# A change to a kernel

A Trainium2 kernel in raw Bass. Each change is traced through the code before it is run; then its result is given, and at the end why.

## The inputs

The reference program's inputs, by name, type and shape:

~~~text
L0_attn_x: float32 [1, 4096, 256]
L0_attn_ln_gamma: float32 [256]
L0_attn_ln_beta: float32 [256]
L0_attn_W_up: float32 [256, 256]
L0_attn_b_up: float32 [256]
L0_attn_conv_w: float32 [128, 1, 3]
L0_attn_conv_b: float32 [128]
L0_attn_W_delta: float32 [128, 128]
L0_attn_b_delta: float32 [128]
L0_attn_W_B: float32 [128, 64]
L0_attn_W_C: float32 [128, 64]
L0_attn_A_log: float32 [128, 64]
L0_attn_D: float32 [128]
L0_attn_W_down: float32 [128, 256]
L0_attn_b_down: float32 [256]
L0_ffn_gate: float32 [256, 8]
L0_ffn_experts_w1: float32 [8, 256, 1024]
L0_ffn_experts_w2: float32 [8, 1024, 256]
L0_ffn_experts_w3: float32 [8, 256, 1024]
~~~

## The kernel

This version passes the check below. Parts that the changes do not touch are left out, as marked.

~~~python
from contextlib import ExitStack
import numpy as np
import concourse.bass as bass
from concourse import mybir
P = 128
T, D, E, I, N = 4096, 256, 8, 1024, 64
NT = T // P
CH = 512
NC = T // CH
TC = CH // P
PAIRS = P // 2
QUADS = PAIRS // 4
SLOT = 256
SH = SLOT // P
TILES = 2 * T // SLOT + E
KS = I // P
WROW = 2 * 2 * P + D
ROW = D + 2
BODY = 2
BODIES = NC // BODY
AHEAD = BODY
LATE = AHEAD
ITS = BODY * PAIRS
BT = TILES // BODIES
PADS = 2 * SH
FULL = 2 * T // SLOT
TR = 4
H_RING, P_RING, A_RING, B_RING = 8, 16, 2, 2
YH_RING = 6
EPS = 1e-5
F32, F32R, I32, U32 = mybir.dt.float32, mybir.dt.float32r, mybir.dt.int32, mybir.dt.uint32
ALU, ACT, AX = mybir.AluOpType, mybir.ActivationFunctionType, mybir.AxisListType
ds = bass.ds
assert TILES % BODIES == 0 and BT % 2 == 0
def body_turns():
    turns = []
    for i in range(BT):
        for k in range(KS):
            if k == TR:
                turns.append(("rows", i + 1, 0))
            turns.append(("step", i, k))
    for j in range(BODY):
        for n, kind in enumerate(("delta", "b", "c")):
            turns.insert(HALF_TURNS * j + 14 + 3 * n, (kind, j, 0))
    return turns
HALF_TURNS = (BT * (KS + 1) + 3 * BODY) // BODY
TURNS = body_turns()
FIRST_SCAN = dict(conv=11, tanh=15, silu=16, log=20, clip=20, b=24, c=28, split=23, store=34)
def body_order():
    order, done, late = [], 0, None
    for s in range(ITS):
        order.append(("mult", s, 0))
        if late is not None:
# ... lines 54 to 57 left out
        late = None
        if done < (s + 1) * len(TURNS) // ITS:
            order.append(("turn", done, 0))
            late = done if TURNS[done][0] == "step" else None
            done += 1
        for name, parts in (("conv", 3), ("silu", 3), ("clip", 1), ("log", 2), ("split", 9), ("store", 1)):
            at = s % PAIRS - FIRST_SCAN[name]
            if 0 <= at < parts:
                order.append((name, s // PAIRS, at))
    return order + [("gate", late, 0), ("hid", late, 0)]
def mamba_and_experts(nc, x, gam, bet, w_up, b_up, conv_w, conv_b, w_dl, b_dl, w_b2, w_c2, a_log,
                      dvec, w_dn, b_dn, gate, w_all, c_ident, c_upper, c_pick, c_win, c_first,
                      c_start, c_token, out):
    with ExitStack() as ctx:
        def sb(name, shape, dt=F32):
            return ctx.enter_context(nc.sbuf_tensor(name, shape, dt))
        def sem(name):
            return ctx.enter_context(nc.semaphore(name))
        x_sorted = nc.dram_tensor("x_sorted", [(TILES + 2) * SLOT, ROW], F32).ap()
        results = nc.dram_tensor("results", [2 * T + PADS * P, D], F32).ap()
        parts_d = nc.dram_tensor("parts_d", [4, P, T], F32).ap()
        tails_d = nc.dram_tensor("tails_d", [P, 2, T], F32).ap()
# ... lines 80 to 85 left out
        arena = sb("arena", [P, (H_RING + P_RING + A_RING + B_RING) * CH])
        stack = sb("stack", [P, 2, 4, CH], F32R)
        pick = sb("pick", [P, QUADS, P], F32R)
        tails = sb("tails", [P, 2, CH])
        carry = sb("carry", [P, PAIRS])
        a_neg = sb("a_neg", [P, PAIRS])
        xg = sb("xg", [P, SH, D])
        goal = sb("goal", [P, BT, SH, 2])
# ... lines 94 to 127 left out
        def small(k, n=NT * E):
            return ring[:, 16 + k // 2, (k % 2) * 256:(k % 2) * 256 + n]
        def stage(k, name):
            at = dict(cv=0, dlt=0, hilo3=0, thl=1, ud=1, thr=2, sr=2, u=3, hilo2=3, ex=4, hilo0=4, ln=5, hilo1=5,
                      wm=6, du=6)[name]
            return spare[:, at, :] if k == LATE else ring[:, 7 * k + at, :]
        def of_chunk(rep, c, at):
            return rep[:, :, :].rearrange("p c t -> p (c t)")[:, ds(c * (CH + 2) + at, CH)]
        def rows_of(slot):
            return ring[:, slot:slot + 2, :].rearrange("p a t -> p (a t)").rearrange("p (n c) -> p n c", c=D)
        banks = [ctx.enter_context(nc.psum_tensor(f"bank{i}", [P, 512], F32)) for i in range(8)]
        dl_bank, du_bank, y_bank = banks[0:2], banks[2:4], banks[4]
        gu_bank, o_bank = banks[5:7], banks[7]
        u_banks = ((banks[0], banks[2], banks[3]), (banks[1], banks[2], banks[3]),
                   [gu_bank[TURNS.index((kind, 0, 0)) % 2] for kind in ("delta", "b", "c")])
        rows_bank = gu_bank[TURNS.index(("rows", BT, 0)) % 2]
        s_x = [sem(f"s_x{i}") for i in range(4)]
        s_first = sem("s_first")
# ... lines 146 to 152 left out
        s_partd = [sem(f"s_partd{k}") for k in range(AHEAD + 1)]
        s_stack = [sem("s_stack0"), sem("s_stack1")]
        s_tails, s_sel, s_exp, s_bm, s_scan = (sem(k) for k in ("s_tails", "s_sel", "s_exp", "s_bm", "s_scan"))
        s_carry, s_cnow, s_hc, s_red, s_gt2, s_gated = (sem(k) for k in ("s_carry", "s_cnow", "s_hc", "s_red", "s_gt2", "s_gated"))
        s_dn, s_add, s_bias = (sem(k) for k in ("s_dn", "s_add", "s_bias"))
# ... lines 158 to 165 left out
        ORDER = body_order()
        CONSTS = 20
        KD = 7
        STORES = 16 * 6
        def ge(eng, s, b, per_body, n):
            if isinstance(b, int) and b * per_body + n <= 0:
                return
            eng.wait_ge(s, b * per_body + n)
        def bodies(eng, body):
            body(0, ORDER)
            with eng.Fori(1, BODIES - 1) as b:
                body(b, ORDER)
            body(BODIES - 1, [o for o in ORDER if o[0] not in FIRST_SCAN
                              and not (o[0] == "turn" and TURNS[o[1]][0] in ("delta", "b", "c"))])
        def begun(b):
            return not isinstance(b, int) or b > 0
        def coming(b, j):
            return b * BODY + AHEAD + j
        def in_pairs(eng, step):
            for c in range(2):
                step(c, c)
            with eng.Fori(1, NC // 2 - 1) as p:
                for k in range(2):
                    step(2 * p + k, k)
            for c in range(NC - 2, NC):
                step(c, c % 2)
        def after(eng, s, n):
            if not isinstance(n, int) or n > 0:
                eng.wait_ge(s, n)
        def half_of(c, k):
            return c // 2 if isinstance(c, int) else (c - k) // 2
        block = ctx.enter_context(nc.Block())
        @block.sync
        def _(sp):
# ... lines 200 to 217 left out
            def store_parts(c, k):
                sp.wait_ge(s_dlt, (c + 1) * KD)
                for n in range(4):
                    sp.dma_start(parts_d[n, :, ds(c * CH, CH)], stage(k, f"hilo{n}")).then_inc(s_partd[k], 16)
                sp.dma_start(tails_d[:, 0, ds(c * CH, CH)], stage(k, "sr")).then_inc(s_partd[k], 16)
                sp.dma_start(tails_d[:, 1, ds(c * CH, CH)], stage(k, "ud")).then_inc(s_partd[k], 16)
            for c in range(AHEAD):
                store_parts(c, c)
            def load_stack(b, k):
                if isinstance(b, int) and b == 0:
                    sp.wait_ge(s_partd[k], STORES)
                else:
                    sp.wait_ge(s_partd[LATE], STORES * (BODY * (b - 1) + k + 1))
                for n in range(4):
                    sp.dma_start(stack[32 * n:32 * n + 32, k, :, :].bitcast(F32),
                                 parts_d[n, :, ds((b * BODY + k) * CH, CH)].rearrange("(g c) t -> c g t", c=32)
                                 ).then_inc(s_stack[k], 16)
            def body(b, order):
                ge(sp, s_sel, b, ITS, -PAIRS)
                load_stack(b, 0)
                for kind, i, r in order:
                    if kind == "scan" and i == 8:
                        ge(sp, s_sel, b, ITS, 0)
                        load_stack(b, 1)
                    if kind == "scan" and i % PAIRS == 16:
                        k = i // PAIRS
                        ge(sp, s_add, b, 2 * BODY, 2 * k)
                        sp.dma_start(tails[:, :, :], tails_d[:, :, ds((b * BODY + k) * CH, CH)]).then_inc(s_tails, 16)
                    if kind == "store":
                        store_parts(coming(b, i), LATE)
                    if kind == "turn" and TURNS[i][0] == "step" and TURNS[i][2] == 0:
                        i = TURNS[i][1]
                        row = sp.value_load(row_i[0:1, ds(b * BT + i, 1)], min_val=0, max_val=(E - 1) * KS)
# ... lines 251 to 265 left out
            def load_rows(c, k):
                after(sp, s_fin, c - 1)
                sp.dma_start(rows_of(6 * k), results[ds(c * CH, CH), :].rearrange("(n p) c -> p n c", p=P)).then_inc(s_ld[k], 16)
                sp.dma_start(rows_of(6 * k + 2), results[ds(c * CH + T, CH), :].rearrange("(n p) c -> p n c", p=P)).then_inc(s_ld[k], 16)
                sp.dma_start(rows_of(6 * k + 4), x[0, ds(c * CH, CH), :].rearrange("(n p) c -> p n c", p=P)).then_inc(s_ld[k], 16)
            load_rows(0, 0)
            load_rows(1, 1)
            def store_out(c, k):
                sp.wait_ge(s_fin, c + 1)
                sp.dma_start(out[0, ds(c * CH, CH), :].rearrange("(n p) c -> p n c", p=P), rows_of(16 + 2 * k)).then_inc(s_st[k], 16)
                if not (isinstance(c, int) and c + 2 >= NC):
                    load_rows(c + 2, k)
            in_pairs(sp, store_out)
# ... lines 279 to 281 left out
        def _(pool):
# ... lines 283 to 295 left out
            def scatter_results(i):
                for s in range(SH):
                    pool.indirect_dma_start(results, bass.IndirectOffsetOnAxis(goal[:, i % BT, s, 0:1].bitcast(U32), 0),
                                            o_sb[:, s, :], None).then_inc(s_res, 16)
            def body(b, order):
                due = None
                for kind, s, r in order:
                    if kind == "turn" and TURNS[s][0] == "step" and TURNS[s][2] == 2 and (TURNS[s][1] > 0 or begun(b)):
                        due = TURNS[s][1] - 1
                    if kind == "scan":
                        k = s // PAIRS
                        if s % PAIRS == 0:
                            ge(pool, s_hc, b, ITS, s)
                            pool.tensor_copy(c_now[:, :], of_chunk(c_rep, b * BODY + k, 2)).then_inc(s_cnow, 1)
                            ge(pool, s_cnow, b, BODY, k + 1)
                        if s % PAIRS == 32:
                            rows = xn[:, ds((b * BODY + k) * TC, TC), 0:D]
                            pool.tensor_tensor(rows, rows, bdn[:, :].unsqueeze(1).broadcast_to([P, TC, D]), ALU.add
                                               ).then_inc(s_bias, 1)
                        ge(pool, s_scan, b, ITS, s + 1)
                        ge(pool, s_red, b, ITS // 4, (s - P_RING) // 4 + 1)
                        if due is not None:
                            ge(pool, s_oev, b, BT, due + 1)
# ... lines 319 to 326 left out
            def add_choices(c, k):
                pool.wait_ge(s_ld[k], 48 * (half_of(c, k) + 1))
                pool.tensor_tensor(rows_of(6 * k), rows_of(6 * k), rows_of(6 * k + 2), ALU.add).then_inc(s_f, 1)
            in_pairs(pool, add_choices)
        @block.scalar
        def _(act):
# ... lines 333 to 364 left out
            def tanhs(c, k):
                act.activation(stage(k, "thl"), stage(k, "cv"), ACT.Tanh)
                act.activation(stage(k, "thr"), b_rep[:, ds(c * CH, CH)], ACT.Tanh).then_inc(s_tanh, 1)
            def softplus(c, k, part):
                if part == 0:
                    act.wait_ge(s_dp, c + 1)
                    act.activation(stage(k, "ex"), u_banks[k][0][:, :], ACT.Abs, bias=vec[:, 10:11]).then_inc(s_sp, 1)
                elif part == 1:
                    act.wait_ge(s_sp, 3 * c + 1)
                    act.activation(stage(k, "ex"), stage(k, "ex"), ACT.Exp, scale=-1.0).then_inc(s_sp, 1)
                else:
                    act.wait_ge(s_sp, 3 * c + 2)
                    act.activation(stage(k, "ln"), stage(k, "ex"), ACT.Ln, bias=1.0).then_inc(s_sp, 1)
            def wait_for_b_or_c(c, m):
                act.wait_ge(s_bc, 2 * c + m + 1)
                if m == 0:
                    act.wait_ge(s_ud, 2 * c + 1)
            def evict_b_or_c(c, k, m):
                if m == 0:
                    act.activation(b_rep[:, ds(c * CH, CH)], u_banks[k][1][:, :], ACT.Copy).then_inc(s_bcev, 1)
                else:
                    act.activation(of_chunk(c_rep, c, 2), u_banks[k][2][:, :], ACT.Copy).then_inc(s_bcev, 1)
# ... lines 387 to 397 left out
            def load_rows(b, i):
                ge(act, s_tr, b, BT, i)
                first_row = b * (BT * SLOT) + i * SLOT
                ge(act, s_res, b, 16 * SH * BT, 16 * SH * (i - BT + 1))
                act.dma_start(xg[:, :, :], x_sorted[ds(first_row, SLOT), 0:D].rearrange("(s p) c -> p s c", p=P)
                              ).then_inc(s_xg, 16)
                act.dma_start(goal[:, i % BT, :, :], x_sorted[ds(first_row, SLOT), D:ROW].rearrange("(s p) c -> p s c", p=P)
                              ).then_inc(s_xg, 16)
            def evict_rows(b, i, bank):
                ge(act, s_tr, b, BT, i + 1)
                act.activation(xgT[:, i % 2, :, :].rearrange("p h t -> p (h t)"), bank[:, :], ACT.Copy).then_inc(s_xgT, 1)
            act.wait_ge(s_scat, 16 * 2 * NT)
            load_rows(0, 0)
            evict_rows(0, 0, rows_bank)
            load_rows(0, 1)
            def evict_out(b, i):
                ge(act, s_o, b, BT * KS, KS * (i + 1))
                ge(act, s_res, b, 16 * SH * BT, 16 * SH * i)
                for s in range(SH):
                    ins = act.activation(o_sb[:, s, :], o_bank[:, s * D:(s + 1) * D], ACT.Identity,
                                         scale=goal[:, i % BT, s, 1:2])
                ins.then_inc(s_oev, 1)
            def save_carry(b, q):
                ge(act, s_scan, b, ITS, 4 * q + 4)
                r, k = (4 * q) % H_RING, q % QUADS
                act.activation(carry[:, 4 * k:4 * k + 4], h_ring[:, r:r + 4, CH - 1], ACT.Copy).then_inc(s_carry, 1)
            def body(b, order):
                with_coming = not (isinstance(b, int) and b == BODIES - 1)
                for kind, i, r in order:
                    if kind == "scan":
                        s, c = i, coming(b, i // PAIRS)
                        work = {FIRST_SCAN[w]: w for w in ("tanh", "b", "c")}.get(s % PAIRS) if with_coming else None
                        if work == "tanh":
                            act.wait_ge(s_cv, c + 1)
                        elif work:
                            wait_for_b_or_c(c, "bc".index(work))
                        ge(act, s_sel, b, ITS, s + 1)
                        ge(act, s_scan, b, ITS, s - A_RING + 1)
                        act.activation(a_ring[:, s % A_RING, :], dl_bank[s % 2][:, :], ACT.Exp,
                                       scale=a_neg[:, s % PAIRS:s % PAIRS + 1]).then_inc(s_exp, 1)
                        if work == "tanh":
                            tanhs(c, LATE)
                        elif work:
                            evict_b_or_c(c, LATE, "bc".index(work))
                        if s % 4 == 1 and (begun(b) or s >= 5):
                            save_carry(b, (s - 5) // 4)
                    elif kind == "log":
                        softplus(coming(b, i), LATE, 1 + r)
                    elif kind == "turn":
                        turn, t, kk = TURNS[i]
                        if turn == "rows":
                            evict_rows(b, t, gu_bank[i % 2])
                            load_rows(b, t + 1)
                        elif turn == "delta":
                            softplus(coming(b, t), LATE, 0)
                        elif turn == "step":
# ... lines 454 to 456 left out
                            act.activation(th[:, :], gu_bank[i % 2][:, 0:SLOT], ACT.Tanh,
                                           scale=0.5).then_inc(s_th, 1)
                            if kk == 1 and (begun(b) or t > 0):
                                evict_out(b, t - 1)
            bodies(act, body)
            save_carry(BODIES, -1)
            evict_out(BODIES, -1)
            def tanh_mix(c, k):
                act.wait_ge(s_f, c + 1)
                after(act, s_fin, c)
                act.activation(rows_of(12), rows_of(6 * k), ACT.Tanh, scale=0.5).then_inc(s_tf, 1)
# ... lines 468 to 470 left out
        def _(v):
            n_st = [0]
            def stat_step(ins):
                n_st[0] += 1
                ins.then_inc(s_stat, 1)
                v.wait_ge(s_stat, n_st[0])
            def inverse_deviation(k):
                stat_step(v.tensor_scalar(ve, mv[:, :, 1], EPS, None, ALU.add))
                v.wait_ge(s_root, k + 1)
                stat_step(v.reciprocal(rs, root))
                stat_step(v.tensor_tensor(root, rs, rs, ALU.mult))
                stat_step(v.tensor_tensor(root, root, ve, ALU.mult))
                stat_step(v.tensor_scalar(root, root, -0.5, 1.5, ALU.mult, ALU.add))
                stat_step(v.tensor_tensor(rs, rs, root, ALU.mult))
            def moments(waits):
                for n in range(NT):
                    if waits and n % 8 == 0:
                        v.wait_ge(s_x[n // 8], 16)
                    ins = v.bn_stats(stat[:, n, :], xn[:, n, 0:D])
                stat_step(ins)
                for n in range(NT):
                    ins = v.bn_aggr(mv[:, n, :], stat[:, n, :])
                stat_step(ins)
            moments(True)
            inverse_deviation(0)
            for n in range(NT):
                ins = v.tensor_scalar(xn[:, n, 0:D], xn[:, n, 0:D], mv[:, n, 0:1], rs[:, n:n + 1], ALU.subtract, ALU.mult)
                if n % TC == TC - 1 and n < NT - 1:
                    ins.then_inc(s_norm1, 1)
            stat_step(ins)
# ... lines 501 to 522 left out
            def link(ins):
                n_rt[0] += 1
                ins.then_inc(s_rt, 1)
                v.wait_ge(s_rt, n_rt[0])
            v.wait_ge(s_logit, NC)
            def ne(a):
                return a.rearrange("p (n e) -> p n e", e=E)
            def wide(a):
                return a.unsqueeze(2).broadcast_to([P, NT, E])
# ... lines 532 to 536 left out
            def one_hot(top, hot):
                link(v.tensor_reduce(top, ne(lg), AX.X, ALU.max))
                link(v.tensor_tensor(ne(cand), ne(lg), wide(top), ALU.is_equal))
                link(v.tensor_tensor(ne(cand), ne(cand), descend, ALU.mult))
                link(v.tensor_reduce(den, ne(cand), AX.X, ALU.max))
                link(v.tensor_tensor(ne(hot), ne(cand), wide(den), ALU.is_equal))
# ... lines 543 to 593 left out
            def conv(c, k, tap):
                cv = stage(k, "cv")
                if tap == 0:
                    if k == LATE:
                        after(v, s_partd[LATE], STORES * (c - AHEAD))
                    v.wait_ge(s_lrev, c + 1)
                    v.tensor_scalar(cv, of_chunk(c_rep, c, 2), half[:, 2:3], half[:, 3:4], ALU.mult, ALU.add).then_inc(s_cvs, 1)
                else:
                    v.wait_ge(s_cvs, 2 * c + tap)
                    v.scalar_tensor_tensor(out=cv, in0=of_chunk(c_rep, c, 2 - tap), scalar=half[:, 2 - tap:3 - tap],
                                           in1=cv, op0=ALU.mult, op1=ALU.add).then_inc(s_cvs if tap == 1 else s_cv, 1)
# ... lines 605 to 617 left out
            def clip(c, k):
                v.wait_ge(s_sp, 3 * c + 1)
                v.tensor_scalar(stage(k, "dlt"), u_banks[k][0][:, :], vec[:, 10:11], 0.0, ALU.add, ALU.max).then_inc(s_dlt, 1)
# ... lines 621 to 657 left out
            for c in range(AHEAD):
                clip(c, c)
                for part in range(9):
                    split(c, c, part)
            v.tensor_copy(pick[:, :, :].rearrange("p a (b k) -> p (a b) k", b=2),
                          cpick.unsqueeze(2).broadcast_to([P, 32, 64])).then_inc(s_setup, 1)
            v.wait_ge(s_aneg, 1)
            v.tensor_scalar(a_neg[:, :], a_neg[:, :], -1.0, None, ALU.mult).then_inc(s_setup, 1)
            v.wait_ge(s_bcev, 2 * AHEAD)
            for k in range(AHEAD):
                v.wait_ge(s_partd[k], STORES)
            def scan(b, s):
                q = s % PAIRS
                ge(v, s_exp, b, ITS, s + 1)
                ge(v, s_bm, b, ITS, s + 1)
                ge(v, s_hc, b, ITS, s - H_RING + 1)
                ge(v, s_carry, b, ITS // 4, (s - H_RING) // 4 + 1)
                v.tensor_tensor_scan(out=h_ring[:, s % H_RING, :], data0=a_ring[:, s % A_RING, :],
                                     data1=b_ring[:, s % B_RING, :], initial=carry[:, q:q + 1],
                                     op0=ALU.mult, op1=ALU.add).then_inc(s_scan, 1)
            def gate_chunk(b, k):
                ge(v, s_red, b, ITS // 4, QUADS * (k + 1))
                ge(v, s_tails, b, 16 * BODY, 16 * (k + 1))
                v.tensor_tensor(gated, y_bank[:, :], tails[:, 0, :], ALU.mult).then_inc(s_gt2, 1)
                ge(v, s_gt2, b, BODY, k + 1)
                v.tensor_tensor(gated, gated, tails[:, 1, :], ALU.add).then_inc(s_gated, 1)
            def add_rows(b, k, h):
                ge(v, s_dn, b, 2 * BODY, 2 * k + h + 1)
                ge(v, s_bias, b, BODY, k + 1)
                rows = xn[:, ds((b * BODY + k) * TC + 2 * h, 2), 0:D]
                v.tensor_tensor(rows, rows, y_bank[:, :].rearrange("p (n c) -> p n c", c=D), ALU.add).then_inc(s_add, 1)
            def body(b, order):
                for kind, i, r in order:
                    if kind == "mult":
                        s = i
                        ge(v, s_sel, b, ITS, s + 1)
                        ge(v, s_scan, b, ITS, s - B_RING + 1)
                        v.tensor_tensor(b_ring[:, s % B_RING, :], du_bank[s % 2][:, :],
                                        b_rep[:, ds((b * BODY + s // PAIRS) * CH, CH)], ALU.mult).then_inc(s_bm, 1)
                    elif kind == "scan":
                        s = i
                        if begun(b) or s > 0:
                            scan(b, s - 1)
                        if begun(b) or s >= PAIRS:
                            k = s // PAIRS - 1
                            if s % PAIRS == 5:
                                gate_chunk(b, k)
                            if s % PAIRS in (7, 9):
                                add_rows(b, k, (s % PAIRS) // 2 - 3)
                    elif kind == "conv":
                        conv(coming(b, i), LATE, r)
                    elif kind == "silu":
                        silu(coming(b, i), LATE, r)
                    elif kind == "clip":
                        clip(coming(b, i), LATE)
                    elif kind == "split":
                        split(coming(b, i), LATE, r)
                    elif kind in ("gate", "hid"):
                        _, t, kk = TURNS[i]
                        k = KS * t + kk
                        if kind == "gate":
                            ge(v, s_th, b, BT * KS, k + 1)
                            ge(v, s_hid, b, BT * KS, k)
                            v.scalar_tensor_tensor(out=gt[:, :], in0=th[:, :], scalar=1.0,
                                                   in1=gu_bank[i % 2][:, 0:SLOT], op0=ALU.add, op1=ALU.mult).then_inc(s_gt, 1)
                        else:
                            ge(v, s_gt, b, BT * KS, k + 1)
                            ge(v, s_o, b, BT * KS, k - 3)
                            v.tensor_tensor(hid[:, k % 4, :], gt[:, :], gu_bank[i % 2][:, SLOT:2 * SLOT],
                                            ALU.mult).then_inc(s_hid, 1)
            bodies(v, body)
            scan(BODIES, -1)
            gate_chunk(BODIES, -1)
            add_rows(BODIES, -1, 0)
            add_rows(BODIES, -1, 1)
            v.wait_ge(s_add, 2 * NC)
            def finish(c, k):
                tf = rows_of(12)
                v.wait_ge(s_tf, c + 1)
                v.scalar_tensor_tensor(out=tf, in0=tf, scalar=1.0, in1=rows_of(6 * k), op0=ALU.add, op1=ALU.mult).then_inc(s_mix, 1)
                v.wait_ge(s_mix, 2 * c + 1)
                v.scalar_tensor_tensor(out=tf, in0=tf, scalar=0.5, in1=xn[:, ds(c * TC, TC), 0:D],
                                       op0=ALU.mult, op1=ALU.mult).then_inc(s_mix, 1)
                v.wait_ge(s_mix, 2 * c + 2)
                after(v, s_st[k], 16 * half_of(c, k))
                v.tensor_tensor(rows_of(16 + 2 * k), tf, rows_of(6 * k + 4), ALU.add).then_inc(s_fin, 1)
            in_pairs(v, finish)
        @block.tensor
        def _(pe):
            pe.wait_ge(s_first, 32)
            def transpose_chunk(src, n0, c):
                for h in range(2):
                    for n in range(TC):
                        ins = pe.transpose(banks[2 * (c % 2) + h][:, n * P:(n + 1) * P], src[:, n0 + n, h * P:(h + 1) * P],
                                           ident[:, :])
                return ins
            def logits(c):
                pe.wait_ge(s_xev, c + 1)
                for n in range(TC):
                    for h in range(2):
                        ins = pe.matmul(banks[6][:, (c * TC + n) * E:(c * TC + n + 1) * E], colsT[c % 2][:, h, n * P:(n + 1) * P],
                                        gsb[:, h, :], start=(h == 0), stop=(h == 1))
                ins.then_inc(s_logit, 1)
            for c in range(NC):
                if c < NC - 1:
                    pe.wait_ge(s_norm1, c + 1)
                else:
                    pe.wait_ge(s_stat, 9)
                after(pe, s_xev, c - 1)
                transpose_chunk(xn, c * TC, c).then_inc(s_xtr, 1)
                if c > 0:
                    logits(c - 1)
            logits(NC - 1)
            pe.wait_ge(s_cst, 16 * CONSTS)
            def left_right(c):
                pe.wait_ge(s_yev, c + 1)
                after(pe, s_lrev, c)
                for m in range(2):
                    for h in range(2):
                        ins = pe.matmul(banks[4 + m][:, :], wup[:, h, m * P:(m + 1) * P], colsT[c % 2][:, h, :],
                                        start=(h == 0), stop=(h == 1))
                ins.then_inc(s_lr, 1)
            def counts():
                pe.wait_ge(s_cnt, 1)
                pe.wait_ge(s_ones, 1)
                pe.matmul(banks[7][:, 0:256], upper, small(7), start=True, stop=True)
                pe.matmul(banks[7][:, 256:512], ones[:, :], small(7), start=True, stop=True).then_inc(s_cnt, 1)
            for c in range(NC):
                pe.wait_ge(s_norm2, c + 1)
                after(pe, s_yev, c - 1)
                if c < 2:
                    pe.wait_ge(s_xev, NC - 1 + c)
                transpose_chunk(yh, (c % YH_RING) * TC, c).then_inc(s_ytr, 1)
                if c > 0:
                    left_right(c - 1)
                if c == 3:
                    counts()
            left_right(NC - 1)
            def product(c, k, m):
                if m == 0:
                    pe.wait_ge(s_u, c + 1)
                w = wdl[:, :] if m == 0 else wbc[:, m - 1, :]
                pe.matmul(u_banks[k][m][:, :], w, stage(k, "u"), start=True, stop=True).then_inc(s_bc if m else s_dp, 1)
            pe.wait_ge(s_yev, NC)
            for c in range(AHEAD):
                for m in range(3):
                    if c and m == 1:
                        pe.wait_ge(s_bcev, 2)
                    product(c, c, m)
            pe.wait_ge(s_bcev, 2 * AHEAD)
            pe.wait_ge(s_dlt, KD * AHEAD)
            pe.wait_ge(s_lrev, NC)
            pe.wait_ge(s_setup, 3)
            live = {}
            def if_live(b, t, products, bank, done):
                t, b = t % BT, b + t // BT
                if not isinstance(b, int) or b * BT + t < FULL:
                    products().then_inc(done, 1)
                    return
                tile = b * BT + t
                if tile not in live:
                    live[tile] = pe.value_load(live_i[0:1, tile:tile + 1], min_val=0, max_val=1)
                with pe.If(live[tile] > 0):
                    products().then_inc(done, 1)
                with pe.Else():
                    pe.matmul(bank[:, 0:2], ident[:, :], ident[:, 0:2], start=True, stop=True).then_inc(done, 1)
            def reduce_quad(b, q):
                i = q % QUADS
                ge(pe, s_hc, b, ITS, 4 * q + 4)
                if i == 0:
                    ge(pe, s_add, b, 2 * BODY, 2 * (q // QUADS))
                for g in range(4):
                    ins = pe.matmul(y_bank[32 * g:32 * g + 32, :], win[:, 30 - 2 * i:62 - 2 * i],
                                    p_ring[:, (4 * q + g) % P_RING, :], start=(i == 0), stop=(i == QUADS - 1),
                                    skip_group_check=True)
                ins.then_inc(s_red, 1)
            def down(b, k, h):
                ge(pe, s_gated, b, BODY, k + 1)
                if h:
                    ge(pe, s_add, b, 2 * BODY, 2 * k + 1)
                for n in range(2):
                    ins = pe.matmul(y_bank[:, n * D:(n + 1) * D], gated[:, (2 * h + n) * P:(2 * h + n + 1) * P], wdn[:, :],
                                    start=True, stop=True)
                ins.then_inc(s_dn, 1)
            def expert_out(b, k):
                i, r = k // KS, k % KS
                ge(pe, s_hid, b, BT * KS, k + 1)
                if r == 0:
                    ge(pe, s_oev, b, BT, i)
                def products():
                    for s in range(SH):
                        ins = pe.matmul(o_bank[:, s * D:(s + 1) * D], hid[:, k % 4, s * P:(s + 1) * P],
                                        wring[:, r, 4 * P:WROW], start=(r == 0 and s == 0), stop=(r == KS - 1),
                                        skip_group_check=True)
                    return ins
                if_live(b, i, products, o_bank, s_o)
            def transpose_rows(b, i, bank):
                ge(pe, s_xg, b, 32 * BT, 32 * (i + 1))
                def products():
                    for h in range(2):
                        for s in range(SH):
                            ins = pe.transpose(bank[:, h * SLOT + s * P:h * SLOT + (s + 1) * P],
                                               xg[:, s, h * P:(h + 1) * P], ident[:, :])
                    return ins
                if isinstance(b, int) and b * BT + i == TILES:
                    products().then_inc(s_tr, 1)
                else:
                    if_live(b, i, products, bank, s_tr)
            def bank_free(b, n, last):
                n -= 2
                while last and n >= 0 and TURNS[n][0] in ("delta", "b", "c"):
                    n -= 2
                kind, t, k = TURNS[n]
                if n < 0:
                    t -= BT
                if kind == "step":
                    ge(pe, s_hid, b, BT * KS, KS * t + k + 1)
                elif kind == "rows":
                    ge(pe, s_xgT, b, BT, t + 1)
                elif kind == "delta":
                    pe.wait_ge(s_dlt, KD * coming(b, t) + 1)
                else:
                    pe.wait_ge(s_bcev, 2 * coming(b, t) + 1 + "bc".index(kind))
            def body(b, order):
                last = isinstance(b, int) and b == BODIES - 1
                for kind, i, _ in order:
                    if kind == "scan":
                        s = i
                        g, i16, par = s % 4, (s % PAIRS) // 4, s // PAIRS
                        if s % PAIRS == 0:
                            ge(pe, s_stack[par], b, 64, 64)
                        ge(pe, s_exp, b, ITS, s - 1)
                        ge(pe, s_bm, b, ITS, s - 1)
                        for rows, bank in ((slice(0, 64), dl_bank), (slice(64, P), du_bank)):
                            ins = pe.matmul(bank[s % 2][:, :], pick[rows, i16, :], stack[rows, par, g, :], start=True, stop=True)
                        ins.then_inc(s_sel, 1)
                        at = s % PAIRS
                        if at % 4 == 0 and at != 8 and (begun(b) or s > 7):
                            reduce_quad(b, s // 4 - 2)
                        if at in (6, 8) and (begun(b) or s > PAIRS):
                            down(b, s // PAIRS - 1, at // 2 - 3)
                        if at == 11:
                            reduce_quad(b, s // 4 - 2)
                    elif kind == "turn":
                        turn, t, kk = TURNS[i]
                        k = KS * t + kk
                        if turn == "step" and (begun(b) or k > 1):
                            expert_out(b, k - 2)
                        bank_free(b, i, last)
                        if turn == "rows":
                            transpose_rows(b, t, gu_bank[i % 2])
                        elif turn == "step":
                            if kk == 0:
                                ge(pe, s_xgT, b, BT, t + 1)
                            ge(pe, s_w[kk], b, 16 * BT, 16 * (t + 1))
                            def products():
                                for m in range(2):
                                    for h in range(2):
                                        ins = pe.matmul(gu_bank[i % 2][:, m * SLOT:(m + 1) * SLOT],
                                                        wring[:, kk, (2 * m + h) * P:(2 * m + h + 1) * P],
                                                        xgT[:, t % 2, h, :], start=(h == 0), stop=(h == 1))
                                return ins
                            if_live(b, t, products, gu_bank[i % 2], s_gu)
                        else:
                            product(coming(b, t), LATE, ("delta", "b", "c").index(turn))
            transpose_rows(0, 0, rows_bank)
            bodies(pe, body)
            reduce_quad(BODIES, -2)
            reduce_quad(BODIES, -1)
            expert_out(BODIES, -2)
            expert_out(BODIES, -1)
            down(BODIES, -1, 0)
            down(BODIES, -1, 1)
def kernel(**inputs):
    import concourse.bacc as bacc
    from concourse.bass_utils import run_bass_kernel_spmd as run
    a = {k: np.ascontiguousarray(v) for k, v in inputs.items()}
    at, ff = "L0_attn_", "L0_ffn_"
    def cols(v, n):
        return np.ascontiguousarray(v.reshape(n, P).T)
    pq = np.arange(P)
    w1 = a[ff + "experts_w1"].reshape(E, 2, P, KS, P).transpose(0, 3, 2, 1, 4)
    w3 = a[ff + "experts_w3"].reshape(E, 2, P, KS, P).transpose(0, 3, 2, 1, 4)
    arrays = dict(
        x=a[at + "x"], gam=cols(a[at + "ln_gamma"], 2), bet=cols(a[at + "ln_beta"], 2), w_up=a[at + "W_up"],
        b_up=cols(a[at + "b_up"], 2), conv_w=a[at + "conv_w"].reshape(P, 3), conv_b=a[at + "conv_b"].reshape(P, 1),
        w_dl=a[at + "W_delta"], b_dl=a[at + "b_delta"].reshape(P, 1),
        w_b2=np.concatenate([a[at + "W_B"]] * 2, 1), w_c2=np.concatenate([a[at + "W_C"]] * 2, 1),
        a_log=np.ascontiguousarray(a[at + "A_log"].reshape(4, QUADS, 2, N).transpose(2, 3, 1, 0).reshape(P, PAIRS)),
        dvec=a[at + "D"].reshape(P, 1), w_dn=a[at + "W_down"], b_dn=a[at + "b_down"], gate=a[ff + "gate"],
        w_all=np.concatenate([np.stack([w1, w3], 3).reshape(E * KS, P, 4 * P),
                              a[ff + "experts_w2"].reshape(E * KS, P, D)], 2),
        c_ident=np.eye(P, dtype=np.float32), c_upper=np.triu(np.ones((P, P), np.float32), 1),
        c_pick=(pq[:, None] % 32 == np.arange(32)[None, :]).astype(np.float32),
        c_win=(np.arange(62)[None, :] == 30 + pq[:, None] // 64).astype(np.float32),
        c_first=np.tile(np.arange(E, 0, -1, dtype=np.float32), (P, 1)),
        c_start=np.tile(np.arange(TILES, dtype=np.float32) * SLOT, (P, 1)),
        c_token=np.arange(T, dtype=np.float32).reshape(NT, P).T.copy(),
    )
    nc = bacc.Bacc("TRN2", target_bir_lowering=False, num_devices=1)
    args = [nc.dram_tensor(f"in_{k}", v.shape, F32, kind="ExternalInput").ap() for k, v in arrays.items()]
    out = nc.dram_tensor("out", (1, T, D), F32, kind="ExternalOutput").ap()
    mamba_and_experts(nc, *args, out)
    r = run(nc, [{f"in_{k}": v for k, v in arrays.items()}], core_ids=[0])
    return r.results[0]["out"]
~~~

## The check

Each version is built for the chip and then run in the instruction-level simulator with its race detector on. The run must end, and the outputs must be finite and agree with the reference within bounds. A version can fail by a data race, a semaphore race, a deadlock, NaN or inf, wrong values, a read of memory that it has not written, or a refusal by the build. The simulator fills memory that was never written with NaN and refuses most reads of bytes that still belong to an earlier tile.

## Change 1, to the kernel above

~~~diff
--- before.py
+++ after.py
@@ -863,6 +863,15 @@
                     products().then_inc(s_tr, 1)
                 else:
                     if_live(b, i, products, bank, s_tr)
+            def spread(b, s):
+                g, i16, par = s % 4, (s % PAIRS) // 4, s // PAIRS
+                if s % PAIRS == 0:
+                    ge(pe, s_stack[par], b, 64, 64)
+                ge(pe, s_exp, b, ITS, s - 1)
+                ge(pe, s_bm, b, ITS, s - 1)
+                for rows, bank in ((slice(0, 64), dl_bank), (slice(64, P), du_bank)):
+                    ins = pe.matmul(bank[s % 2][:, :], pick[rows, i16, :], stack[rows, par, g, :], start=True, stop=True)
+                ins.then_inc(s_sel, 1)
             def bank_free(b, n, last):
                 n -= 2
                 while last and n >= 0 and TURNS[n][0] in ("delta", "b", "c"):
@@ -883,21 +892,17 @@
                 for kind, i, _ in order:
                     if kind == "scan":
                         s = i
-                        g, i16, par = s % 4, (s % PAIRS) // 4, s // PAIRS
-                        if s % PAIRS == 0:
-                            ge(pe, s_stack[par], b, 64, 64)
-                        ge(pe, s_exp, b, ITS, s - 1)
-                        ge(pe, s_bm, b, ITS, s - 1)
-                        for rows, bank in ((slice(0, 64), dl_bank), (slice(64, P), du_bank)):
-                            ins = pe.matmul(bank[s % 2][:, :], pick[rows, i16, :], stack[rows, par, g, :], start=True, stop=True)
-                        ins.then_inc(s_sel, 1)
+                        if s % 4 or s == 0:
+                            spread(b, s)
                         at = s % PAIRS
-                        if at % 4 == 0 and at != 8 and (begun(b) or s > 7):
-                            reduce_quad(b, s // 4 - 2)
+                        if at % 4 == 3 and at != 7 and (begun(b) or s > 3):
+                            reduce_quad(b, s // 4 - 1)
                         if at in (6, 8) and (begun(b) or s > PAIRS):
                             down(b, s // PAIRS - 1, at // 2 - 3)
-                        if at == 11:
+                        if at == 9:
                             reduce_quad(b, s // 4 - 2)
+                        if s % 4 == 3 and s < ITS - 1:
+                            spread(b, s + 1)
                     elif kind == "turn":
                         turn, t, kk = TURNS[i]
                         k = KS * t + kk
@@ -922,7 +927,6 @@
                             product(coming(b, t), LATE, ("delta", "b", "c").index(turn))
             transpose_rows(0, 0, rows_bank)
             bodies(pe, body)
-            reduce_quad(BODIES, -2)
             reduce_quad(BODIES, -1)
             expert_out(BODIES, -2)
             expert_out(BODIES, -1)
~~~

### Trace

1. The diff by hunk.
   - Hunk 1: new local `spread(b, s)` on TensorE, with the removed select code. It touches `s_stack`, `s_exp`, `s_bm`, `dl_bank`, `du_bank`, `pick`, `stack`, `s_sel`.
   - Hunk 2, select: `spread(b, s)` runs at its own scan only if `s % 4 or s == 0`; `spread(b, s + 1)` runs at the end of scan s when `s % 4 == 3 and s < ITS - 1`.
   - Hunk 2, reductions: `at % 4 == 0`, quad `s // 4 - 2`, becomes `at % 4 == 3`, quad `s // 4 - 1`; the excluded scan 8 becomes 7, and the deferred first quad moves from scan 11 to scan 9. `y_bank`, `p_ring`, `s_red`, `s_hc`, `s_add`.
   - Hunk 3: `reduce_quad(BODIES, -2)` leaves the tail.

2. Is each select issued once and in order? ITS = 128. Own-scan calls: 0, 1, 2, 3, 5, 6, 7, 9, ... At s=3 spread(4) follows spread(3); scan 4 issues none. At s=63 spread(64) goes out, and at s=123 spread(124). At s=127 `s < ITS - 1` is false, and the next body's s=0 issues its own. The sequence is 0..127, one `s_sel` increment each, so the counts that the other engines wait for keep their meaning.

3. Is each quad reduced once and in order? In body 0, s=3 fails `s > 3`; s=7 is excluded; s=9 gives 9//4-2 = 0; s=11 gives 1; s=15 gives 2; s=63 gives 14; s=67 gives 15; s=71 has at=7 and is excluded; s=73 gives 16; s=75 gives 17; s=127 gives 30. In later bodies s=3 gives -1, the previous body's quad 31. After the last body, quad 30 is already done at s=127, so the tail needs only `reduce_quad(BODIES, -1)`. Each body contributes 32 in order, which matches the `ITS // 4` count of `s_red`.

4. Does the early select overwrite a bank still being read? spread(s+1) waits `s_exp` and `s_bm` at b*128+s. The last readers of that parity are exp(s-1) and mult(s-1), which bring those counts to s. The waits travelled inside the function, so the reuse of `dl_bank[s % 2]` and `du_bank[s % 2]` stays guarded. At s=63 the `s_stack[par]` wait with par=1 also runs, because spread(64) has s % PAIRS == 0.

5. Can spread(64) at scan 63 stall on its stack? SP issues `load_stack(b, 1)` at its scan 8 after `s_sel` reaches b*128, plus part stores of the previous body. None of these needs TensorE past scan 63. In the other direction, `load_stack(b + 1, 0)` waits `s_sel` for 64 selects of body b, hence all readers of stack half 0; order is unchanged by step 2.

6. Can a quad wait for something TensorE has not yet issued? Quad q now sits at s=4q+7 and waits `s_hc` 4q+4. That needs Pool's product 4q+3, which needs DVE's scan(4q+3), issued at DVE's order entry 4q+4. DVE first passes mult(4q+4), needing `s_sel` 4q+5; selects up to 4q+7 are already issued. Example q=1, s=11: `s_hc` 8 needs scan(7) at DVE entry 8, needing select 8, which went out at s=7. Middle, q=14, s=63: `s_hc` 60 needs scan(59) at entry 60 and select 60. Last, q=30, s=127: scan(123) at entry 124.

7. Quad -1 at s=3: `s_hc` b*128 needs the prior body's scan(127), run at DVE entry 0, behind mult(0). Select 0 was issued at s=0. Quad 15 at s=67 needs scan(63) at entry 64 and select 64, issued at s=63. Neither forms a cycle.

8. Pool may also stop before the product on `s_red` or `s_oev`. At Pool entry 4q+3 the ring wait is (4q+3-16)//4+1 = q-3 quads, all earlier than q. `s_oev` for a tile set due at step kk=2 rests on expert_out(k=KS*t-1), issued at TensorE turn (t,1), before that point in the order. Part of Pool's body is left out, but the printed waits close. ACT's `evict_out` waits on older `s_res` only.

9. Is scan 9 late enough for the first quad of a chunk? It waits `s_add` 2*(q//16) plus 4b, so both `add_rows` of the previous chunk. The second runs at DVE entry 9, behind mult(9), which needs select 9. Since 9 % 4 = 1, spread(9) is issued above the reduction. It also needs `s_dn` from down(h=1) at TensorE scan 8. DVE's scan(8) there needs one `s_hc` and quad 0's `s_carry`, saved by ACT at s=5. Hence no cycle. At scan 8 it would have failed to guarantee select 9, as spread(9) is not yet out; scan 9 avoids that.

10. `y_bank` neighbours. Quad -1 at s=3 precedes down(h=0) at 6, which waits `s_gated`; `gate_chunk` at DVE entry 5 waits `s_red` for all 16 quads. That gate completes its read before down writes. down(h=1) at 8 waits `s_add` 2k+1 from DVE entry 7, which needs select 7, issued. The `start=True` quad at 9 waits for both additions. The Trainium skill says in its PSUM page that TensorE against a VectorE access in one bank and quadrant collides; these waits order every such pair. Its rule that `first_mm` clears the whole bank in the quadrants written is harmless here: only quad 0 of each chunk starts, after the old contents are consumed, and spreads between quads go to other banks.

11. `p_ring` reuse: Pool writes slot s%16 after `s_red` (s-16)//4+1, and the quad reads after `s_hc`. Deferring quad 0 to s=9 is earlier than scan 11, so Pool's ring never waits on a later event. Quad 0 finishes before Pool needs it at s=16.

12. Turns after the early select: at s=19 spread(20) now precedes the delta turn, whose `s_u` comes from silu at DVE entries 16..18, needing at most select 18. At s=23 and 27 the b and c products stand before ACT's entries 24 and 28, as ACT needs; spread(24) needs only exp(22), and spread(28) only exp(26). The silu body and lines 54 to 57 of the order are not printed; every turn dependency seen points backwards.

13. Legality: operands, slices and shapes in `spread` are the removed ones; `rows`, `bank` and `ins` are local, and `g`, `i16`, `par` are recomputed from the passed s. No space changes.

14. Weighing: no lost wait, missed quad or cycle appears. The riskiest new access is the `start=True` quad into `y_bank` at scan 9, closed by `ge(pe, s_add, b, 2 * BODY, 2 * (q // QUADS))` with select 9 issued above it. The likeliest alternative is a deadlock through an unprinted wait. The forecast is a pass.

Verdict before the run: it passes the check (chance of passing: 92 in 100).

### Result

The version passed the check.

## Why change 1 passed

A near version deadlocked:

~~~text
DeadlockException: Deadlock detected!
simulate(): machine quiescent with 21 timeline(s) still parked — deadlock:
  Core 0: PE waits for DVE, DVE waits for PE.
  The program has branches, so an instruction said to be still to come may never run.
  Core 0: PE is stuck at I-16003 (Matmult, kernel.py:830): s_add (Sem156) is 1 and must be >= 2. DVE I-10293 (TensorTensor, kernel.py:688) would add 1, but comes 6 instructions after I-10284, where DVE is stuck; 10 more instructions would add to it.
[cut]
~~~

From that version to this one:

~~~diff
--- before.py
+++ after.py
@@ -864,4 +864,13 @@
                 else:
                     if_live(b, i, products, bank, s_tr)
+            def spread(b, s):
+                g, i16, par = s % 4, (s % PAIRS) // 4, s // PAIRS
+                if s % PAIRS == 0:
+                    ge(pe, s_stack[par], b, 64, 64)
+                ge(pe, s_exp, b, ITS, s - 1)
+                ge(pe, s_bm, b, ITS, s - 1)
+                for rows, bank in ((slice(0, 64), dl_bank), (slice(64, P), du_bank)):
+                    ins = pe.matmul(bank[s % 2][:, :], pick[rows, i16, :], stack[rows, par, g, :], start=True, stop=True)
+                ins.then_inc(s_sel, 1)
             def bank_free(b, n, last):
                 n -= 2
@@ -884,7 +893,6 @@
                     if kind == "scan":
                         s = i
-                        g, i16, par = s % 4, (s % PAIRS) // 4, s // PAIRS
-                        if s % PAIRS == 0:
-                            ge(pe, s_stack[par], b, 64, 64)
+                        if s % 4 or s == 0:
+                            spread(b, s)
                         at = s % PAIRS
                         if at % 4 == 3 and at != 7 and (begun(b) or s > 3):
@@ -894,9 +902,6 @@
                         if at == 9:
                             reduce_quad(b, s // 4 - 2)
-                        ge(pe, s_exp, b, ITS, s - 1)
-                        ge(pe, s_bm, b, ITS, s - 1)
-                        for rows, bank in ((slice(0, 64), dl_bank), (slice(64, P), du_bank)):
-                            ins = pe.matmul(bank[s % 2][:, :], pick[rows, i16, :], stack[rows, par, g, :], start=True, stop=True)
-                        ins.then_inc(s_sel, 1)
+                        if s % 4 == 3 and s < ITS - 1:
+                            spread(b, s + 1)
                     elif kind == "turn":
                         turn, t, kk = TURNS[i]
~~~

The easiest place to break was the deferred first quad of a chunk. At scan 73 of body 0, `reduce_quad(b, s // 4 - 2)` is quad 16, and `ge(pe, s_add, b, 2 * BODY, 2 * (q // QUADS))` asks for `s_add` 2. The second of those increments is DVE's `add_rows(b, 0, 1)` at entry 73. It stands behind mult(73), which waits for `s_sel` 74, that is, for select 73.

In this version `if s % 4 or s == 0: spread(b, s)` issues select 73 (73 % 4 = 1) above the reduction, so DVE can pass and add.

The near version put the select below the reductions. TensorE then waited at quad 16 for an addition that sits behind a select it had not yet issued. Its message shows this: PE stuck at I-16003 with `s_add` 1 and needing 2, the missing increment at DVE I-10293, and DVE parked earlier at I-10284. That I-10284 is mult(73) waiting on `s_sel` is likely; the message does not print that wait.

The rule comes from the code and the message: each engine's wait must not stand above the instruction that lets the other engine reach the increment. The selects moved early, at `s % 4 == 3`, keep their `s_exp` and `s_bm` waits, so bank reuse stays ordered.

The trace in hindsight. Step 9 decided it: it found that the scan-9 reduction needs select 9 above it, the point where the near version stopped.

False words:
- Step 6, "Quad q now sits at s=4q+7": quads 0 and 16 sit at 9 and 73; steps 3 and 9 place them rightly.
- Step 8, "waits on older `s_res` only": `evict_out` also waits on `s_o` for KS*(i+1).
- Step 10, "only quad 0 of each chunk starts": the matmuls of `down` also write `y_bank` with `start=True`; each is a whole group in itself, and the waits that step 10 names put them after the gate has read the sums.
- Step 12, "spread(24) needs only exp(22), and spread(28) only exp(26)": mult(22) and mult(26) are needed too, through `s_bm`.

None changes the outcome. Steps 8 and 12 rested partly on left-out lines of Pool, silu and the order. The pass settles the doubt about a deadlock there, in the simulator; a chip run was not run.

To carry over. When a select or other producer is moved past a reduction on one in-order engine, trace each wait of that reduction back through the other engine's queue, and check that every select standing ahead of the awaited increment is already issued.
